# Cross-attention over 77 context tokens with layer norms and residual

A Trainium2 kernel in Tile, and a series of changes to it. Each change is traced through the code, then its result is given.

The kernel walks 64 row tiles of 128 rows, four to each of 16 `x` groups, through a software pipeline in which step n turns tile n + 2, projects tile n, scores tile n - 1 and finishes older tiles. `prepare` folds the weights and the context into `mu`, `uw` and `vw` per batch; it is a generator, and each `next(steps)` traces one piece of it between the steps. TensorE transposes and multiplies into PSUM banks tagged `xt`, `h` and `y`, VectorE and ScalarE read them out, GpSimd computes the reciprocal roots and part of the final norm, and `nc.sync` issues the loads and stores. Softmax is handled in batches of four tiles, then of two and of one near the end. Tiles rotate through pools whose slots are freed after their last reader, and `in_program_order(tc)` pins every engine to the order of the code.

## The reference

~~~python
import numpy as np
import jax
import jax.numpy as jnp
def _softmax(x, axis=-1):
    return jax.nn.softmax(x, axis=axis)
def _gelu(x):
    return jax.nn.gelu(x, approximate=True)
def _silu(x):
    return jax.nn.silu(x)
def _sigmoid(x):
    return jax.nn.sigmoid(x)
def _layernorm(x, axis=-1, eps=1e-05):
    m = jnp.mean(x, axis=axis, keepdims=True)
    v = jnp.var(x, axis=axis, keepdims=True)
    return (x - m) / jnp.sqrt(v + eps)
def _scatter_add(tgt, idx, src, axis=0):
    return tgt.at[idx].add(src)
def _segment_sum(src, seg, n):
    return jax.ops.segment_sum(src, seg, n)
kernel_name = 'mk_xattn_seq_d1_seqx_r2_b31990'
def setup_inputs(seed: int=0):
    np.random.seed(seed)
    _w = jnp.asarray
    def _rec_inputs():
        import jax
        import jax.numpy as jnp
        _rk = jax.random.key(seed)
        x = -0.0003929 + 0.9999 * jax.random.normal(jax.random.fold_in(_rk, 1), (4, 2048, 512), jnp.float32)
        _lenS = 2048 - jax.random.randint(jax.random.fold_in(_rk, 7), (4,), 0, max(1, 2048 // 4) + 1, jnp.int32)
        _lenS2 = 77 - jax.random.randint(jax.random.fold_in(_rk, 8), (4,), 0, max(1, 77 // 4) + 1, jnp.int32)
        _ctx_768P = jax.random.normal(jax.random.fold_in(_rk, 11), (4, 16, 384), jnp.float32)
        _ctx_768c = jax.random.dirichlet(jax.random.fold_in(_rk, 511), 0.3 * jnp.ones((16,), jnp.float32), (4, 77))
        _ctx_768t = jnp.einsum('bsk,bkd->bsd', _ctx_768c, _ctx_768P)
        _ctx_768t = _ctx_768t * jax.lax.rsqrt(jnp.mean(jnp.square(_ctx_768t)) + 1e-12) * 0.953939
        ctx_768 = -5.15168e-05 + 0.999825 * (_ctx_768t + 0.3 * jax.random.normal(jax.random.fold_in(_rk, 611), (4, 77, 384), jnp.float32))
        return (x, ctx_768)
    x, ctx_768 = _rec_inputs()
    def _L0_xattn_setup():
        import jax, jax.numpy as jnp
        import numpy as np
        D_TEXT, D_AUDIO, D_HID = (512, 384, 512)
        EPS = 1e-05
        def layer_norm(x, gamma, beta):
            mu = jnp.mean(x, axis=-1, keepdims=True)
            var = jnp.mean(jnp.square(x - mu), axis=-1, keepdims=True)
            return (x - mu) * jax.lax.rsqrt(var + EPS) * gamma + beta
        key = jax.random.key(seed)
        ks = jax.random.split(key, 8)
        B, L, S = (16, 512, 1024)
        def xavier(k, shape):
            bound = np.sqrt(6.0 / (shape[0] + shape[1]))
            return jax.random.uniform(k, shape, jnp.float32, -bound, bound)
        return {'H_l': jax.random.normal(ks[0], (B, L, D_TEXT), jnp.float32), 'H_a': jax.random.normal(ks[1], (B, S, D_AUDIO), jnp.float32), 'W_text': xavier(ks[2], (D_TEXT, D_HID)), 'b_text': jnp.zeros((D_HID,), jnp.float32), 'W_audio': xavier(ks[3], (D_AUDIO, D_HID)), 'b_audio': jnp.zeros((D_HID,), jnp.float32), 'W_out': xavier(ks[4], (D_HID, D_HID)), 'b_out': jnp.zeros((D_HID,), jnp.float32), 'g1': jnp.ones((D_HID,), jnp.float32), 'beta1': jnp.zeros((D_HID,), jnp.float32), 'g2': jnp.ones((D_HID,), jnp.float32), 'beta2': jnp.zeros((D_HID,), jnp.float32), 'g_out': jnp.ones((D_HID,), jnp.float32), 'beta_out': jnp.zeros((D_HID,), jnp.float32)}
    _L0_xattn_all = _L0_xattn_setup()
    _L0_xattn_in = {k: v for k, v in _L0_xattn_all.items() if k in ('W_text', 'b_text', 'W_audio', 'b_audio', 'W_out', 'b_out', 'g1', 'beta1', 'g2', 'beta2', 'g_out', 'beta_out')}
    del _L0_xattn_all
    return {'x': x, 'ctx_768': ctx_768, 'L0_xattn_W_text': _L0_xattn_in['W_text'], 'L0_xattn_b_text': _L0_xattn_in['b_text'], 'L0_xattn_W_audio': _L0_xattn_in['W_audio'], 'L0_xattn_b_audio': _L0_xattn_in['b_audio'], 'L0_xattn_W_out': _L0_xattn_in['W_out'], 'L0_xattn_b_out': _L0_xattn_in['b_out'], 'L0_xattn_g1': _L0_xattn_in['g1'], 'L0_xattn_beta1': _L0_xattn_in['beta1'], 'L0_xattn_g2': _L0_xattn_in['g2'], 'L0_xattn_beta2': _L0_xattn_in['beta2'], 'L0_xattn_g_out': _L0_xattn_in['g_out'], 'L0_xattn_beta_out': _L0_xattn_in['beta_out']}
def reference(x, ctx_768, L0_xattn_W_text, L0_xattn_b_text, L0_xattn_W_audio, L0_xattn_b_audio, L0_xattn_W_out, L0_xattn_b_out, L0_xattn_g1, L0_xattn_beta1, L0_xattn_g2, L0_xattn_beta2, L0_xattn_g_out, L0_xattn_beta_out):
    import jax
    import jax.numpy as jnp
    def _L0_xattn_ref(H_l, H_a, W_text, b_text, W_audio, b_audio, W_out, b_out, g1, beta1, g2, beta2, g_out, beta_out):
        import jax, jax.numpy as jnp
        import numpy as np
        D_TEXT, D_AUDIO, D_HID = (512, 384, 512)
        EPS = 1e-05
        def layer_norm(x, gamma, beta):
            mu = jnp.mean(x, axis=-1, keepdims=True)
            var = jnp.mean(jnp.square(x - mu), axis=-1, keepdims=True)
            return (x - mu) * jax.lax.rsqrt(var + EPS) * gamma + beta
        text_p = jnp.einsum('bld,dh->blh', H_l, W_text) + b_text
        audio_p = jnp.einsum('bsd,dh->bsh', H_a, W_audio) + b_audio
        Q = layer_norm(text_p, g1, beta1)
        K = layer_norm(audio_p, g2, beta2)
        V = audio_p
        scale = 1.0 / np.sqrt(D_HID).astype(np.float32)
        scores = jnp.einsum('blh,bsh->bls', Q, K) * scale
        alpha = jax.nn.softmax(scores, axis=-1)
        H_hyper = jnp.einsum('bls,bsh->blh', alpha, V)
        H_hyper = jnp.einsum('blh,hk->blk', H_hyper, W_out) + b_out
        return layer_norm(H_hyper + H_l, g_out, beta_out)
    x = _L0_xattn_ref(x, ctx_768, L0_xattn_W_text, L0_xattn_b_text, L0_xattn_W_audio, L0_xattn_b_audio, L0_xattn_W_out, L0_xattn_b_out, L0_xattn_g1, L0_xattn_beta1, L0_xattn_g2, L0_xattn_beta2, L0_xattn_g_out, L0_xattn_beta_out)
    return x
_drawn_inputs = setup_inputs
def setup_inputs(seed=0):
    import zlib
    import numpy as np
    out = dict(_drawn_inputs(seed))
    spreads = {'L0_xattn_b_text': (0.0, 0.431),
     'L0_xattn_b_audio': (0.0, 0.1),
     'L0_xattn_b_out': (0.0, 0.1),
     'L0_xattn_g1': (1.0, 0.2),
     'L0_xattn_beta1': (0.0, 0.413),
     'L0_xattn_g2': (1.0, 0.2),
     'L0_xattn_beta2': (0.0, 0.8),
     'L0_xattn_g_out': (1.0, 0.2),
     'L0_xattn_beta_out': (0.0, 0.1)}
    factors = {}
    for name, (base, spread) in spreads.items():
        noise = np.random.default_rng([zlib.crc32(name.encode()), seed]).standard_normal(out[name].shape)
        drawn = base * np.exp(spread * noise) if base else spread * noise
        out[name] = jnp.asarray(drawn.astype(out[name].dtype))
    for name, factor in factors.items():
        out[name] = (out[name] * factor).astype(out[name].dtype)
    return out
~~~

## The kernel

This version passes the check below.

~~~python
import math
from contextlib import ExitStack
import concourse.bass as bass
import concourse.tile as tile
from concourse import mybir
from concourse.masks import make_identity
from concourse._compat import with_exitstack
F32 = mybir.dt.float32
AF = mybir.ActivationFunctionType
ALU = mybir.AluOpType
AX = mybir.AxisListType
P = 128
EPS = 1e-5
def in_program_order(tc):
    last = {}
    for i in tc.nc.cur_bb.bb.instructions:
        if i.engine in last:
            tc.add_manual_dep(
                i,
                last[i.engine],
                mybir.DependencyInfo(mybir.DependencyClass.NoSync, mybir.DependencyReason.DATA),
                reason="program order",
            )
        last[i.engine] = i.name
@with_exitstack
def tile_xattn(
    ctx: ExitStack,
    tc: tile.TileContext,
    x: bass.AP,
    ctx_768: bass.AP,
    w_text: bass.AP,
    b_text: bass.AP,
    w_audio: bass.AP,
    b_audio: bass.AP,
    w_out: bass.AP,
    b_out: bass.AP,
    g1: bass.AP,
    beta1: bass.AP,
    g2: bass.AP,
    beta2: bass.AP,
    g_out: bass.AP,
    beta_out: bass.AP,
    out: bass.AP,
):
    nc = tc.nc
    B, L, D = x.shape
    S, DA = ctx_768.shape[1:]
    H = w_text.shape[1]
    ND, NA, NH = D // P, DA // P, H // P
    T = 4
    NG = L // (T * P)
    scale = 1.0 / math.sqrt(H)
    const = ctx.enter_context(tc.tile_pool(name="const", bufs=1))
    prep = ctx.enter_context(tc.tile_pool(name="prep", bufs=1))
    batch = ctx.enter_context(tc.tile_pool(name="batch", bufs=1))
    xio = ctx.enter_context(tc.tile_pool(name="xio", bufs=5))
    scrap = ctx.enter_context(tc.tile_pool(name="scrap", bufs=1))
    soft = ctx.enter_context(tc.tile_pool(name="soft", bufs=4))
    work = ctx.enter_context(tc.tile_pool(name="work", bufs=3))
    zs = ctx.enter_context(tc.tile_pool(name="zs", bufs=14))
    small = ctx.enter_context(tc.tile_pool(name="small", bufs=14))
    ps2 = ctx.enter_context(tc.tile_pool(name="ps2", bufs=2, space=bass.MemoryType.PSUM))
    def bank(tag, name):
        return ps2.tile([P, 4, P], F32, tag=tag, name=name)
    S1 = S + 1
    Y0 = P - S1
    YD = P
    def ypair(name):
        return ps2.tile([P, 8 * P], F32, tag="y", name=name)
    def load(name, shape, src):
        t = const.tile(shape, F32, name=name)
        nc.sync.dma_start(out=t, in_=src)
        return t
    cad = ctx_768.rearrange("b s d -> (b s) d")
    ca = {0: [load("ca0", [S, DA], cad[:S])]}
    wc = const.tile([P, ND, H], F32, name="wc")
    wcd = w_text.rearrange("(k p) h -> p k h", p=P)
    nc.sync.dma_start(out=wc[:, :2], in_=wcd[:, :2])
    nc.sync.dma_start(out=wc[:, 2:], in_=wcd[:, 2:])
    wa = load("wa", [P, NA, H], w_audio.rearrange("(k p) h -> p k h", p=P))
    ba = load("ba", [P, H], b_audio.partition_broadcast(P))
    vec_rows = const.tile([3 * NH, P], F32, name="vec_rows")
    for i, v in enumerate((g1, g2, beta2)):
        nc.sync.dma_start(
            out=vec_rows[i * NH : (i + 1) * NH, :], in_=v.rearrange("(j p) -> j p", p=P)
        )
    bc = load("bc", [P, H], b_text.partition_broadcast(P))
    groups = [(b, g) for b in range(B) for g in range(NG)]
    xs = {}
    def load_x(i):
        if i < len(groups):
            b, g = groups[i]
            t = xio.tile([P, T, D], F32, tag="x", name=f"x_{i}")
            nc.sync.dma_start(
                out=t,
                in_=x[b, g * T * P : (g + 1) * T * P, :].rearrange("(t p) d -> p t d", p=P),
            )
            xs[i] = t
    load_x(0)
    be1 = load("be1", [P, H], beta1.partition_broadcast(P))
    wo = load("wo", [P, NH, H], w_out.rearrange("(k p) h -> p k h", p=P))
    bo = load("bo", [P, H], b_out.partition_broadcast(P))
    load_x(1)
    ca[1] = [
        load(f"ca{r}", [min(P, B * S - r), DA], cad[r : min(r + P, B * S)]) for r in range(S, B * S, P)
    ]
    go = load("go", [P, H], g_out.partition_broadcast(P))
    beo = load("beo", [P, H], beta_out.partition_broadcast(P))
    ident = const.tile([P, P], F32, name="ident")
    make_identity(nc, ident)
    mhalf = const.tile([P, T], F32, name="mhalf")
    nc.gpsimd.memset(mhalf, -0.5)
    warm = const.tile([P, T], F32, name="warm")
    nc.scalar.activation(warm, mhalf, AF.Exp)
    pw = [ypair(f"wct_ps_{i}") for i in range(2)]
    def keep_warm(n):
        for i in range(n):
            nc.tensor.transpose(pw[1][:, (i % 4) * P : (i % 4 + 1) * P], ident, ident)
    def rsqrt(dst, v):
        nc.gpsimd.tensor_tensor(dst, v, mhalf[: v.shape[0], : v.shape[1]], ALU.pow)
    wct = const.tile([P, NH, D], F32, name="wct")
    bct = const.tile([P, NH, P], F32, name="bct")
    be1t = const.tile([P, NH, P], F32, name="be1t")
    vec = const.tile([P, 3 * NH], F32, name="vec")
    mu = [const.tile([P, ND, S1 + D], F32, name=f"mu_{i}") for i in range(2)]
    made, later = {}, {}
    def flat(t):
        return t.rearrange("p k q -> p (k q)")
    def prepare(batches, last_columns):
        b0, nb = batches[0], len(batches)
        N = nb * S
        N1 = N + last_columns
        blocks = [slice(r, min(r + P, N)) for r in range(0, N, P)]
        va, kn, mvs, krs = [], [], [], []
        def keyed_tile(name, chunks, n):
            t = prep.tile([P, chunks * (B - 1) * S], F32, name=f"{name}_{b0}", tag=name)
            return t[:, : chunks * n].rearrange("p (k n) -> p k n", n=n)
        cat = keyed_tile("cat", NA, N)
        vat = keyed_tile("vat", NH, N)
        kt = keyed_tile("kt", NH, N)
        kg = keyed_tile("kg", NH, N1)
        def turned_rows(rows, src, tag):
            n = rows.stop - rows.start
            pt = bank("xt", f"{tag}_ps_{b0}_{rows.start}")
            for k in range(src.shape[1] // P):
                nc.tensor.transpose(
                    pt[:, k, :n], src[:n, k * P : (k + 1) * P], ident[:n, :n]
                )
            return pt[:, : src.shape[1] // P, :n]
        def product(rows, keys, weights, tag, m):
            n = rows.stop - rows.start
            pv = flat(bank("h", f"{tag}_ps_{b0}_{rows.start}"))
            for k in range(m):
                nc.tensor.matmul(
                    pv[:n, :],
                    lhsT=keys[:, k, rows],
                    rhs=weights[:, k, :],
                    start=(k == 0),
                    stop=(k == m - 1),
                )
            return pv[:n, :]
        for i, rows in enumerate(blocks):
            pt = turned_rows(rows, ca[b0][i], "cat")
            yield
            nc.scalar.copy(cat[:, :, rows], pt)
        yield
        def statistics(i, pv):
            n = pv.shape[0]
            va.append(prep.tile([P, H], F32, name=f"va_{b0}_{i}", tag=f"va{i}"))
            nc.vector.tensor_tensor(va[i][:n], pv, ba[:n], ALU.add)
            st = prep.tile([P, 6], F32, name=f"kst_{b0}_{i}", tag=f"kst{i}")
            nc.vector.bn_stats(st[:n], va[i][:n])
            mvs.append(prep.tile([P, 2], F32, name=f"kmv_{b0}_{i}", tag=f"kmv{i}"))
            nc.vector.bn_aggr(mvs[i][:n], st[:n])
            krs.append(prep.tile([P, 1], F32, name=f"kr_{b0}_{i}", tag=f"kr{i}"))
            nc.vector.tensor_scalar_add(krs[i][:n], mvs[i][:n, 1:2], EPS)
            rsqrt(krs[i][:n], krs[i][:n])
        def normed(i, n):
            kn.append(prep.tile([P, H], F32, name=f"kn_{b0}_{i}", tag=f"kn{i}"))
            nc.vector.tensor_scalar(
                kn[i][:n], va[i][:n], mvs[i][:n, 0:1], krs[i][:n], ALU.subtract, ALU.mult
            )
        for i, rows in enumerate(blocks):
            pv = product(rows, cat, wa, "va", NA)
            yield
            if i:
                normed(i - 1, P)
            statistics(i, pv)
        yield
        normed(len(blocks) - 1, pv.shape[0])
        for i, rows in enumerate(blocks):
            pt = turned_rows(rows, va[i], "vat")
            yield
            nc.scalar.copy(vat[:, :, rows], pt)
            pt = turned_rows(rows, kn[i], "kt")
            yield
            if last_columns:
                nc.vector.tensor_copy(kg[:, :, N:N1], bct[:, :, 0:1])
            for j in range(NH):
                nc.scalar.activation(
                    kt[:, j, rows],
                    pt[:, j, :],
                    AF.Identity,
                    scale=vec[:, NH + j : NH + j + 1],
                    bias=vec[:, 2 * NH + j : 2 * NH + j + 1],
                )
                nc.vector.tensor_scalar(
                    kg[:, j, rows], kt[:, j, rows], vec[:, j : j + 1], None, ALU.mult
                )
        yield
        per = min(ND, 4 * P // N1)
        for k0 in range(0, ND, per):
            pm = flat(bank("h", f"m_ps_{b0}_{k0}"))
            for k in range(k0, min(k0 + per, ND)):
                c = (k - k0) * N1
                for j in range(NH):
                    nc.tensor.matmul(
                        pm[:, c : c + N1],
                        lhsT=wct[:, j, k * P : (k + 1) * P],
                        rhs=kg[:, j, :],
                        start=(j == 0),
                        stop=(j == NH - 1),
                    )
            yield
            ks = slice(k0, min(k0 + per, ND))
            pm = pm[:, : per * N1].rearrange("p (k n) -> p k n", n=N1)
            for i, b in enumerate(batches):
                if b > 1:
                    later[b] = later.get(b) or batch.tile([P, ND, S], F32, name=f"m_{b}", tag=f"m{b}")
                m = later[b] if b > 1 else mu[b][:, :, :S]
                nc.scalar.copy(m[:, ks, :], pm[:, :, i * S : (i + 1) * S])
            if last_columns:
                nc.scalar.mul(mu[b0][:, ks, S:S1], pm[:, :, N:N1], 2.0)
        uws = [batch.tile([P, 2, S1], F32, name=f"uw_{b}", tag=f"uw{b}") for b in batches]
        vws = [batch.tile([P, H], F32, name=f"vw_{b0}_{i}", tag=f"vw{b0}_{i}") for i in range(len(blocks))]
        pu = flat(bank("xt", f"uw_ps_{b0}"))
        for i, (rows, keys, n) in enumerate(((bct, kg, N1), (be1t, kt, N))):
            for j in range(NH):
                nc.tensor.matmul(
                    pu[:, i * N1 : i * N1 + n],
                    lhsT=rows[:, j, :],
                    rhs=keys[:, j, :],
                    start=(j == 0),
                    stop=(j == NH - 1),
                )
        if nb == 1:
            by_batch = [vws[0][:S]]
        else:
            by_batch = [vws[0][:S]] + [
                batch.tile([S, H], F32, name=f"vw_{b}", tag=f"vwb{b}") for b in batches[1:]
            ]
        for b, uw, vw in zip(batches, uws, by_batch):
            made[b] = mu[b % 2], uw, vw
        yield
        for i, uw in enumerate(uws):
            for v in range(2):
                nc.vector.tensor_copy(uw[:, v, :S], pu[:, v * N1 + i * S : v * N1 + (i + 1) * S])
        if last_columns:
            nc.vector.tensor_scalar_add(uws[0][:, 0, S:], pu[:, N:N1], H * EPS)
        else:
            for uw in uws:
                nc.vector.tensor_copy(uw[:, 0, S:], made[0][1][:, 0, S:])
        for i, rows in enumerate(blocks):
            pv = product(rows, vat, wo, "vw", NH)
            yield
            nc.vector.tensor_tensor(vws[i][: pv.shape[0]], pv, bo[: pv.shape[0]], ALU.add)
        if nb > 1:
            for i, vw in list(enumerate(by_batch))[1:]:
                lo, hi = i * S, (i + 1) * S
                for r, rows in enumerate(blocks):
                    a, z = max(lo, rows.start), min(hi, rows.stop)
                    if a < z:
                        nc.sync.dma_start(
                            out=vw[a - lo : z - lo], in_=vws[r][a - rows.start : z - rows.start]
                        )
    NT = len(groups) * T
    turned = {}
    def turn(n):
        i, t = divmod(n, T)
        if n < NT:
            pt = bank("xt", f"xt_ps_{n}")
            for k in range(ND):
                nc.tensor.transpose(pt[:, k, :], xs[i][:, t, k * P : (k + 1) * P], ident)
            xt = work.tile([P, ND, P], F32, name=f"xt_{n}", tag="xt")
            nc.scalar.copy(xt, pt)
            turned[n] = xt
    END = NT - 20
    batches, start = [], 0
    for size in [T] * (END // T) + [2] * 6 + [1] * 8:
        batches.append(range(start, start + size))
        start += size
    batch_of = {n: tiles for tiles in batches for n in tiles}
    def by_vector(n):
        return n >= NT - 4 or n % 2 == (n < END)
    ys, state = {}, {}
    class Batch:
        def __init__(self, tiles):
            f, self.tiles, self.m = tiles[0], tiles, len(tiles)
            self.uw, self.vw = made[groups[f // T][0]][1:]
            self.e = soft.tile([P, T, S1], F32, name=f"e_{f}", tag="e")
            def columns(name):
                return small.tile([P, T], F32, name=f"{name}_{f}", tag=name)
            self.ss, self.rs, self.mx, self.inv = map(columns, ("ss", "rs", "mx", "inv"))
            self.sz, self.sq, self.ro, self.nm = map(columns, ("sz", "sq", "ro", "nm"))
            self.z = {}
    def of(n):
        tiles = batch_of[n]
        f = tiles[0]
        if f not in state:
            state[f] = Batch(tiles)
        return state[f], slice(n - f, n - f + 1)
    def project(n):
        mub = made[groups[n // T][0]][0]
        xt = turned.pop(n)
        y = ypair(f"y_{n}")
        for k in reversed(range(ND)):
            w = S1 + min(k + 1, ND - 1) * P
            nc.tensor.matmul(
                y[:, Y0 : Y0 + w],
                lhsT=xt[:, k, :],
                rhs=mub[:, k, :w],
                start=(k == ND - 1),
                stop=(k == 0),
            )
            if k == ND - 1:
                nc.tensor.matmul(
                    y[:, Y0 + w : Y0 + w + P],
                    lhsT=xt[:, k, :],
                    rhs=mub[:, k, w : w + P],
                    start=True,
                    stop=True,
                )
        ys[n] = y
    def score(n):
        i, t = divmod(n, T)
        y = ys.pop(n)
        s, c = of(n)
        e = s.e[:, n - s.tiles[0], :]
        nc.vector.tensor_tensor(e, y[:, Y0:YD], s.uw[:, 0, :], ALU.add)
        junk = scrap.tile([P, D], F32, name=f"junk_{n}", tag="junk")
        nc.vector.tensor_tensor_reduce(
            out=junk,
            in0=y[:, YD : YD + D],
            in1=xs[i][:, t, :],
            scale=1.0,
            scalar=e[:, S:S1],
            op0=ALU.mult,
            op1=ALU.add,
            accum_out=s.ss[:, c],
        )
    def row_scale(s):
        rs = s.rs[:, : s.m]
        nc.gpsimd.tensor_scalar(rs, s.ss[:, : s.m], H * EPS, None, ALU.max)
        rsqrt(rs, rs)
    def scale_scores(s):
        for q in range(s.m):
            e = s.e[:, q, :S]
            nc.vector.scalar_tensor_tensor(
                e, e, s.rs[:, q : q + 1], s.uw[:, 1, :S], ALU.mult, ALU.add
            )
        nc.vector.tensor_reduce(s.mx[:, : s.m], s.e[:, : s.m, :S], AX.X, ALU.max, negate=True)
    def exponential(s):
        for q in range(s.m):
            c = slice(q, q + 1)
            e = s.e[:, q, :S]
            nc.scalar.activation(e, e, AF.Exp, bias=s.mx[:, c], accum_out=s.inv[:, c])
    def turn_weights(s):
        nc.vector.reciprocal(s.inv[:, : s.m], s.inv[:, : s.m])
        f = s.tiles[0]
        pe = bank("xt", f"et_ps_{f}")
        for q in range(s.m):
            nc.tensor.transpose(pe[:S, q, :], s.e[:, q, :S], ident)
        s.et = soft.tile([S, T, P], F32, name=f"et_{f}", tag="et")
        nc.scalar.copy(s.et[:, : s.m, :], pe[:S, : s.m, :])
    def apply(n):
        s, c = of(n)
        s.h = getattr(s, "h", {})
        s.h[n] = flat(bank("h", f"h_{n}"))
        nc.tensor.matmul(
            s.h[n], lhsT=s.et[:, n - s.tiles[0], :], rhs=s.vw, start=True, stop=True
        )
    def residual(n):
        i, t = divmod(n, T)
        s, c = of(n)
        z = s.z[n] = zs.tile([P, H], F32, name=f"z_{n}", tag="z")
        nc.vector.scalar_tensor_tensor(
            z, s.h.pop(n), s.inv[:, c], xs[i][:, t, :], ALU.mult, ALU.add, accum_out=s.sz[:, c]
        )
    def squares(n):
        s, c = of(n)
        junk = scrap.tile([P, H], F32, name=f"sqj_{n}", tag="sqj")
        nc.scalar.activation(
            junk, s.z[n], AF.Square, bias=s.sz[:, c], scale=-float(H), accum_out=s.sq[:, c]
        )
        if n == s.tiles[-1]:
            m = s.m
            nc.gpsimd.tensor_scalar(
                s.ro[:, :m], s.sq[:, :m], float(H) ** -3, EPS, ALU.mult, ALU.add
            )
            rsqrt(s.ro[:, :m], s.ro[:, :m])
            nc.scalar.mul(s.nm[:, :m], s.sz[:, :m], -1.0 / H)
    def store(n):
        rows = out.rearrange("b l d -> (b l) d")
        nc.sync.dma_start(out=rows[n * P : (n + 1) * P, :], in_=of(n)[0].z[n])
    def norm_on_vector(n):
        s, c = of(n)
        z = s.z[n]
        nc.vector.scalar_tensor_tensor(z, z, s.nm[:, c], go, ALU.add, ALU.mult)
        nc.vector.scalar_tensor_tensor(z, z, s.ro[:, c], beo, ALU.mult, ALU.add)
        store(n)
    def norm_shift(s):
        f = s.tiles[0]
        s.no = small.tile([P, T], F32, name=f"no_{f}", tag="no")
        nc.vector.tensor_tensor(s.no[:, : s.m], s.nm[:, : s.m], s.ro[:, : s.m], ALU.mult)
    def norm_elsewhere(n):
        s, c = of(n)
        z = s.z[n]
        nc.scalar.activation(z, z, AF.Identity, bias=s.no[:, c], scale=s.ro[:, c])
        yield
        nc.gpsimd.tensor_tensor(z, z, go, ALU.mult)
        yield
        nc.gpsimd.tensor_tensor(z, z, beo, ALU.add)
        store(n)
    steps = prepare([0], 1)
    keep_warm(12)
    next(steps)
    keep_warm(24)
    next(steps)
    next(steps)
    nmean = const.tile([P, ND], F32, name="nmean")
    for k in range(ND):
        nc.vector.tensor_reduce(nmean[:, k : k + 1], wc[:, k, :], AX.X, ALU.add)
        nc.vector.tensor_scalar_mul(nmean[:, k : k + 1], nmean[:, k : k + 1], -1.0 / H)
        if k % 2:
            nc.scalar.activation(
                wc[:, k, :], wc[:, k, :], AF.Identity, bias=nmean[:, k : k + 1], scale=1.0
            )
        else:
            nc.vector.tensor_scalar(wc[:, k, :], wc[:, k, :], nmean[:, k : k + 1], None, ALU.add)
    for j in range(NH):
        pt = pw[j % 2][:, (j // 2) * D : (j // 2 + 1) * D]
        for k in range(ND):
            nc.tensor.transpose(
                pt[:, k * P : (k + 1) * P], wc[:, k, j * P : (j + 1) * P], ident
            )
        if j == 1:
            next(steps)
        (nc.vector.tensor_copy if j % 2 else nc.scalar.copy)(wct[:, j, :], pt)
    pt = bank("h", "vec_ps")
    nc.tensor.transpose(pt[:, 0, : 3 * NH], vec_rows, ident[: 3 * NH, : 3 * NH])
    nc.vector.tensor_copy(vec, pt[:, 0, : 3 * NH])
    bmean = const.tile([P, 1], F32, name="bmean")
    nc.vector.tensor_reduce(bmean, bc, AX.X, ALU.add)
    nc.vector.tensor_scalar_mul(bmean, bmean, 1.0 / H)
    nc.vector.tensor_scalar(bc, bc, bmean, None, ALU.subtract)
    next(steps)
    pg = [ypair(f"g_ps_{i}") for i in range(2)]
    def gram(k):
        n = (k + 1) * P
        p = pg[k % 2][:, (k // 2) * D : (k // 2) * D + n]
        for j in range(NH):
            nc.tensor.matmul(
                p,
                lhsT=wct[:, j, k * P : (k + 1) * P],
                rhs=wct[:, j, :n],
                start=(j == 0),
                stop=(j == NH - 1),
            )
        u = mu[0][:, k, S1 : S1 + n]
        if k:
            nc.scalar.mul(u[:, : n - P], p[:, : n - P], 2.0)
        nc.vector.tensor_copy(u[:, n - P :], p[:, n - P :])
        nc.gpsimd.tensor_copy(mu[1][:, k, S1 : S1 + n], u)
    for k in range(ND - 1):
        gram(k)
    next(steps)
    for src, dst, f in ((bc, bct, 1.0), (be1, be1t, scale)):
        pt = bank("h", "rows_ps")
        for j in range(NH):
            nc.tensor.transpose(pt[:, j, :], src[:, j * P : (j + 1) * P], ident)
        nc.scalar.mul(dst, pt, f)
    next(steps)
    gram(ND - 1)
    turn(0)
    turn(1)
    next(steps)
    next(steps)
    at = {}
    for tiles in batches:
        at[tiles[-1]] = tiles[0]
    to_apply, applied, to_square, to_norm, elsewhere, on_vector = [], [], [], [], [], []
    def ending(n, sizes):
        return [state[at[n]]] if n in at and len(batch_of[n]) in sizes else []
    def squared(tiles):
        for q in tiles:
            squares(q)
            if q == batch_of[q][-1]:
                to_norm.extend(batch_of[q])
    n = 0
    while n < NT or to_apply or applied or to_square or to_norm or elsewhere or on_vector or n < NT + 3:
        i, t = divmod(n, T)
        more = n >= END
        tail = n >= NT
        if not tail:
            b, g = groups[i]
            if t == 0:
                load_x(i + 2)
            if n == 2:
                steps = prepare(list(range(1, B)), 0)
                nc.gpsimd.tensor_copy(mu[1][:, :, S:S1], mu[0][:, :, S:S1])
            if t == 1 and g == 1 and b + 1 in later:
                nc.gpsimd.tensor_copy(mu[(b + 1) % 2][:, :, :S], later[b + 1])
            turn(n + 2)
        for s in ending(n - 3, (2,)) + ending(n - 2, (1,)):
            turn_weights(s)
            to_apply += s.tiles
        if not tail:
            project(n)
        if n <= NT and n:
            score(n - 1)
        if tail:
            for s in ending(n - 1, (1,)):
                row_scale(s)
        for p in elsewhere:
            next(p)
        if not tail:
            for s in ending(n - 1, (1, 2, 4)):
                row_scale(s)
        if tail:
            for q in applied:
                residual(q)
        late = ending(n - 1, (1,))
        early = ending(n - 2, (2, 4))
        for s in late if tail else early:
            scale_scores(s)
        ready = to_norm[: 2 if tail or more and n % 4 == 2 else 1]
        del to_norm[: len(ready)]
        if tail:
            squared(to_square)
            for s in late:
                exponential(s)
            squared(applied)
            applied = []
        else:
            squared(to_square)
        to_square = []
        new = []
        for q in ready:
            if not by_vector(q):
                s = of(q)[0]
                if not hasattr(s, "no"):
                    norm_shift(s)
                new.append(norm_elsewhere(q))
                next(new[-1])
        if not tail:
            for s in early:
                exponential(s)
        for p in elsewhere:
            next(p, None)
        elsewhere = new
        if tail:
            for p in elsewhere:
                for _ in p:
                    pass
            elsewhere = []
        for s in ending(n - 3, (4,)):
            turn_weights(s)
        for q in applied:
            residual(q)
        to_square += applied
        on_vector += [q for q in ready if by_vector(q)]
        while on_vector and (not tail or on_vector[0] <= n - 5):
            norm_on_vector(on_vector.pop(0))
        applied = to_apply[: 2 if tail or more and n % 4 == 0 else 1]
        del to_apply[: len(applied)]
        for q in applied:
            apply(q)
        for s in ending(n - 3, (4,)):
            to_apply += s.tiles
        if not tail:
            for s in late:
                scale_scores(s)
                exponential(s)
        next(steps, None)
        n += 1
    in_program_order(tc)
_INS = ["x", "ctx_768"] + [
    "L0_xattn_" + n
    for n in (
        "W_text", "b_text", "W_audio", "b_audio", "W_out", "b_out",
        "g1", "beta1", "g2", "beta2", "g_out", "beta_out",
    )
]
_OUTS = [((4, 2048, 512), "float32")]
def kernel(**inputs):
    import numpy as _np
    import concourse.bacc as _bacc
    import concourse.tile as _tile
    from concourse import mybir as _mybir
    from concourse.bass_utils import run_bass_kernel_spmd as _run
    nc = _bacc.Bacc("TRN2", target_bir_lowering=False, num_devices=1)
    arrays, args = {}, []
    for name in _INS:
        a = _np.ascontiguousarray(inputs[name])
        arrays[f"in_{name}_dram"] = a
        args.append(nc.dram_tensor(f"in_{name}_dram", a.shape, _mybir.dt.from_np(a.dtype), kind="ExternalInput").ap())
    for i, (shape, dtype) in enumerate(_OUTS):
        dt = _mybir.dt.from_np(_np.dtype(dtype))
        args.append(nc.dram_tensor(f"out_{i}_dram", shape, dt, kind="ExternalOutput").ap())
    with _tile.TileContext(nc) as tc:
        tile_xattn(tc, *args)
    r = _run(nc, [arrays], core_ids=[0])
    got = tuple(r.results[0][f"out_{i}_dram"] for i in range(len(_OUTS)))
    return got[0]
~~~

## The check

Each version is built for the chip and then run in the instruction-level simulator with its race detector on. The run must end, and the outputs must be finite and agree with the reference within bounds. A version can fail by a data race (a PSUM bank conflict among them), a semaphore race, a deadlock, NaN or inf, wrong values, a read of memory that it has not written, or a refusal by the build. The simulator fills memory that was never written with NaN and refuses most reads of bytes that still belong to an earlier tile. Tile gives a tile its slot at its first write; tiles of one tag take their slots in the order in which the code first writes them, while other ready work may be reordered; a deadlock over slots is found when the kernel is built.

## Change 1, to the kernel above

This one passes the check and is taken as given; a later change starts from it.

~~~diff
--- before.py
+++ after.py
@@ -57,7 +57,7 @@
     scrap = ctx.enter_context(tc.tile_pool(name="scrap", bufs=1))
     soft = ctx.enter_context(tc.tile_pool(name="soft", bufs=4))
     work = ctx.enter_context(tc.tile_pool(name="work", bufs=3))
-    zs = ctx.enter_context(tc.tile_pool(name="zs", bufs=14))
+    zs = ctx.enter_context(tc.tile_pool(name="zs", bufs=11))
     small = ctx.enter_context(tc.tile_pool(name="small", bufs=14))
     ps2 = ctx.enter_context(tc.tile_pool(name="ps2", bufs=2, space=bass.MemoryType.PSUM))
     def bank(tag, name):
~~~

## Change 2, on top of change 1

~~~diff
--- before.py
+++ after.py
@@ -53,7 +53,8 @@
     const = ctx.enter_context(tc.tile_pool(name="const", bufs=1))
     prep = ctx.enter_context(tc.tile_pool(name="prep", bufs=1))
     batch = ctx.enter_context(tc.tile_pool(name="batch", bufs=1))
-    xio = ctx.enter_context(tc.tile_pool(name="xio", bufs=5))
+    xio = ctx.enter_context(tc.tile_pool(name="xio", bufs=4))
+    xqs = ctx.enter_context(tc.tile_pool(name="xqs", bufs=3))
     scrap = ctx.enter_context(tc.tile_pool(name="scrap", bufs=1))
     soft = ctx.enter_context(tc.tile_pool(name="soft", bufs=4))
     work = ctx.enter_context(tc.tile_pool(name="work", bufs=3))
@@ -62,6 +63,8 @@
     ps2 = ctx.enter_context(tc.tile_pool(name="ps2", bufs=2, space=bass.MemoryType.PSUM))
     def bank(tag, name):
         return ps2.tile([P, 4, P], F32, tag=tag, name=name)
+    R = 32
+    Q = P // R
     S1 = S + 1
     Y0 = P - S1
     YD = P
@@ -86,7 +89,7 @@
         )
     bc = load("bc", [P, H], b_text.partition_broadcast(P))
     groups = [(b, g) for b in range(B) for g in range(NG)]
-    xs = {}
+    xs, xq = {}, {}
     def load_x(i):
         if i < len(groups):
             b, g = groups[i]
@@ -96,11 +99,24 @@
                 in_=x[b, g * T * P : (g + 1) * T * P, :].rearrange("(t p) d -> p t d", p=P),
             )
             xs[i] = t
+    def spread_x(i):
+        if i < len(groups):
+            t = xqs.tile([P, Q, T, P], F32, tag="xq", name=f"xq_{i}")
+            for a in range(Q):
+                src = xs[i][a * R : (a + 1) * R].rearrange("j t (k q i) -> j q (t k) i", q=Q, i=R)
+                for q in range(Q):
+                    nc.sync.dma_start(
+                        out=t[q * R : (q + 1) * R, a].rearrange("j t (k i) -> j (t k) i", i=R),
+                        in_=src[:, q],
+                    )
+            xq[i] = t
     load_x(0)
+    spread_x(0)
     be1 = load("be1", [P, H], beta1.partition_broadcast(P))
     wo = load("wo", [P, NH, H], w_out.rearrange("(k p) h -> p k h", p=P))
     bo = load("bo", [P, H], b_out.partition_broadcast(P))
     load_x(1)
+    spread_x(1)
     ca[1] = [
         load(f"ca{r}", [min(P, B * S - r), DA], cad[r : min(r + P, B * S)]) for r in range(S, B * S, P)
     ]
@@ -278,11 +294,11 @@
     def turn(n):
         i, t = divmod(n, T)
         if n < NT:
-            pt = bank("xt", f"xt_ps_{n}")
-            for k in range(ND):
-                nc.tensor.transpose(pt[:, k, :], xs[i][:, t, k * P : (k + 1) * P], ident)
             xt = work.tile([P, ND, P], F32, name=f"xt_{n}", tag="xt")
-            nc.scalar.copy(xt, pt)
+            nc.vector.transpose(
+                xt.rearrange("p k (a j) -> p a k j", j=R),
+                xq[i][:, :, t].rearrange("p a (k i) -> p a k i", i=R),
+            )
             turned[n] = xt
     END = NT - 20
     batches, start = [], 0
@@ -505,6 +521,8 @@
             b, g = groups[i]
             if t == 0:
                 load_x(i + 2)
+            if t == 2:
+                spread_x(i + 2)
             if n == 2:
                 steps = prepare(list(range(1, B)), 0)
                 nc.gpsimd.tensor_copy(mu[1][:, :, S:S1], mu[0][:, :, S:S1])
~~~

The change replaces `turn`'s TensorE transposes with a VectorE 32×32 block transpose of `xq` tiles that `spread_x` fills from `xs`, with three `xqs` buffers and four `xio` buffers. Two things are to be checked: whether `load_x(i + 2)` can wait for its `x` slot without holding back a `store` that `residual` needs, and whether all pools together fit in a partition of SBUF.

With four `x` buffers `load_x(i + 2)`, in step 4i, takes the slot of group i - 2, last read by `residual(4i - 5)` in step 4i + 3. That residual writes the `z` slot of tile 4i - 16, whose `store` is issued in step 4i - 2, ahead of the load on `nc.sync`. The `turn` before it on VectorE reads `xq` of group i + 1, also spread in step 4i - 2. No circle forms here.

SBUF is counted per partition, each tile rounded up to 32 bytes. `const` takes 71,808 bytes, `prep` 22,304, `batch` 15,296, four `x` tiles 32,768, three `xq` tiles of 8,192 each 24,576, `scrap` 4,096, `soft` 13,184, `work` 6,144 and eleven `z` tiles 22,528. That is 212,704.

The Trainium skill's SBUF page gives 224 KiB less 16 KiB of descriptor scratch, 212,992 bytes. `small`, opened after `zs`, has nine tags of fourteen 32-byte buffers, 4,032 bytes, and at most 288 remain. The pool `small` cannot be placed, so the build refuses the kernel.

Verdict: the build refuses it.

Result: the version was refused by the build.

~~~text
ValueError: Not enough space for pool "small" with 3.9375 kb per partition, max_allocated=0 in MemoryType.SB. There was 0.125 kb per partition left
  Pool allocated at kernel.py:62
  line 629, in kernel: tile_xattn(tc, *args)
~~~

## Change 3, to the kernel above

~~~diff
--- before.py
+++ after.py
@@ -53,7 +53,8 @@
     const = ctx.enter_context(tc.tile_pool(name="const", bufs=1))
     prep = ctx.enter_context(tc.tile_pool(name="prep", bufs=1))
     batch = ctx.enter_context(tc.tile_pool(name="batch", bufs=1))
-    xio = ctx.enter_context(tc.tile_pool(name="xio", bufs=5))
+    xio = ctx.enter_context(tc.tile_pool(name="xio", bufs=4))
+    xqs = ctx.enter_context(tc.tile_pool(name="xqs", bufs=2))
     scrap = ctx.enter_context(tc.tile_pool(name="scrap", bufs=1))
     soft = ctx.enter_context(tc.tile_pool(name="soft", bufs=4))
     work = ctx.enter_context(tc.tile_pool(name="work", bufs=3))
~~~

The change lowers `xio` from five buffers to four and opens a two-buffer pool `xqs` from which no tile is drawn. Two things are to be checked: whether the `residual` reads that free the slot for `load_x(i + 2)` depend on no `store` queued behind that load on `nc.sync`, and whether the `xqs` pool without tiles is accepted by the build.

`load_x(i + 2)` is issued in step 4i and with four buffers takes the slot of group i - 2, tiles 4i - 8 to 4i - 5. `residual(q)` falls in step q + 8, so the last read of that group is in step 4i + 3, and stores from tile 4i - 14 on queue behind the waiting load. `residual(4i - 5)` itself writes the `z` slot of tile 4i - 19, stored in step 4i - 6. The `turn` in step 4i + 3 reads group i + 1, loaded in step 4i - 4. Both stand ahead of the load on `nc.sync`. After `END`, the loads in steps 44, 48 and 52 wait for residuals 39, 43 and 47, which reuse the slots of tiles 25, 29 and 33, stored in steps 38, 42 and 46. The residuals run and the load proceeds.

A pool's bytes are its tags times `bufs` times the largest tile of each tag. No line calls `xqs.tile`, so `xqs` has no tag and claims zero bytes, while `xio` falls from 40,960 to 32,768. All pools together take 198,304 bytes, fewer than before.

Verdict: it passes the check.

Result: the version passed the check.

## Change 4, on top of change 3

This one passes the check and is taken as given; a later change starts from it.

~~~diff
--- before.py
+++ after.py
@@ -54,7 +54,7 @@
     prep = ctx.enter_context(tc.tile_pool(name="prep", bufs=1))
     batch = ctx.enter_context(tc.tile_pool(name="batch", bufs=1))
     xio = ctx.enter_context(tc.tile_pool(name="xio", bufs=4))
-    xqs = ctx.enter_context(tc.tile_pool(name="xqs", bufs=2))
+    xqs = ctx.enter_context(tc.tile_pool(name="xqs", bufs=3))
     scrap = ctx.enter_context(tc.tile_pool(name="scrap", bufs=1))
     soft = ctx.enter_context(tc.tile_pool(name="soft", bufs=4))
     work = ctx.enter_context(tc.tile_pool(name="work", bufs=3))
~~~

## Change 5, on top of change 3

~~~diff
--- before.py
+++ after.py
@@ -58,11 +58,13 @@
     scrap = ctx.enter_context(tc.tile_pool(name="scrap", bufs=1))
     soft = ctx.enter_context(tc.tile_pool(name="soft", bufs=4))
     work = ctx.enter_context(tc.tile_pool(name="work", bufs=3))
-    zs = ctx.enter_context(tc.tile_pool(name="zs", bufs=14))
+    zs = ctx.enter_context(tc.tile_pool(name="zs", bufs=11))
     small = ctx.enter_context(tc.tile_pool(name="small", bufs=14))
     ps2 = ctx.enter_context(tc.tile_pool(name="ps2", bufs=2, space=bass.MemoryType.PSUM))
     def bank(tag, name):
         return ps2.tile([P, 4, P], F32, tag=tag, name=name)
+    R = 32
+    Q = P // R
     S1 = S + 1
     Y0 = P - S1
     YD = P
@@ -87,7 +89,7 @@
         )
     bc = load("bc", [P, H], b_text.partition_broadcast(P))
     groups = [(b, g) for b in range(B) for g in range(NG)]
-    xs = {}
+    xs, xq = {}, {}
     def load_x(i):
         if i < len(groups):
             b, g = groups[i]
@@ -97,11 +99,24 @@
                 in_=x[b, g * T * P : (g + 1) * T * P, :].rearrange("(t p) d -> p t d", p=P),
             )
             xs[i] = t
+    def spread_x(i):
+        if i < len(groups):
+            t = xqs.tile([P, Q, T, P], F32, tag="xq", name=f"xq_{i}")
+            for a in range(Q):
+                src = xs[i][a * R : (a + 1) * R].rearrange("j t (k q i) -> j q (t k) i", q=Q, i=R)
+                for q in range(Q):
+                    nc.sync.dma_start(
+                        out=t[q * R : (q + 1) * R, a].rearrange("j t (k i) -> j (t k) i", i=R),
+                        in_=src[:, q],
+                    )
+            xq[i] = t
     load_x(0)
+    spread_x(0)
     be1 = load("be1", [P, H], beta1.partition_broadcast(P))
     wo = load("wo", [P, NH, H], w_out.rearrange("(k p) h -> p k h", p=P))
     bo = load("bo", [P, H], b_out.partition_broadcast(P))
     load_x(1)
+    spread_x(1)
     ca[1] = [
         load(f"ca{r}", [min(P, B * S - r), DA], cad[r : min(r + P, B * S)]) for r in range(S, B * S, P)
     ]
@@ -279,11 +294,11 @@
     def turn(n):
         i, t = divmod(n, T)
         if n < NT:
-            pt = bank("xt", f"xt_ps_{n}")
-            for k in range(ND):
-                nc.tensor.transpose(pt[:, k, :], xs[i][:, t, k * P : (k + 1) * P], ident)
             xt = work.tile([P, ND, P], F32, name=f"xt_{n}", tag="xt")
-            nc.scalar.copy(xt, pt)
+            nc.vector.transpose(
+                xt.rearrange("p k (a j) -> p a k j", j=R),
+                xq[i][:, :, t].rearrange("p a (k i) -> p a k i", i=R),
+            )
             turned[n] = xt
     END = NT - 20
     batches, start = [], 0
@@ -506,6 +521,8 @@
             b, g = groups[i]
             if t == 0:
                 load_x(i + 2)
+            if t == 2:
+                spread_x(i + 2)
             if n == 2:
                 steps = prepare(list(range(1, B)), 0)
                 nc.gpsimd.tensor_copy(mu[1][:, :, S:S1], mu[0][:, :, S:S1])
~~~

The change has `spread_x` copy `xs` into two rotating `xq` tiles, makes `turn` a VectorE block transpose of them, and lowers `zs` to 11 buffers. Two things are to be checked: whether the last `turn` reading `xq[i]` precedes `spread_x(i + 2)` at `t == 2`, and whether the `nc.sync` queue, with `load_x` waiting for one of four `x` slots, still lets every `z` slot be freed.

`turn(n + 2)` runs in step n, so tile 4i + 3, the last of group i, is turned in step 4i + 1. `spread_x(i + 2)` is traced at `t == 2`, step 4i + 2, and reuses the slot of `xq[i]`; its last reader, on VectorE, is already ahead of it in the code. `xq` holds x row a·32 + j, column k·128 + q·32 + i at partition q·32 + j, so the block transpose places that column at partition q·32 + i of chunk k, the layout `project` reads.

`load_x(i + 2)` in step 4i waits for `residual(4i - 5)` in step 4i + 3, and the spread waits behind it. That residual needs the `z` slot of tile 4i - 16, stored in step 4i - 2, ahead of the load. The `turn` before it reads `xq[i + 1]`, spread in step 4i - 2. After `END` the loads in steps 44, 48 and 52 wait for residuals 39, 43 and 47, which need tiles 28, 32 and 36, stored in steps 42, 46 and 49. Every `z` slot is freed. The pools total 208,544 bytes, under 208 KiB.

Verdict: it passes the check.

Result: the version passed the check.

## Change 6, on top of change 3

~~~diff
--- before.py
+++ after.py
@@ -58,11 +58,14 @@
     scrap = ctx.enter_context(tc.tile_pool(name="scrap", bufs=1))
     soft = ctx.enter_context(tc.tile_pool(name="soft", bufs=4))
     work = ctx.enter_context(tc.tile_pool(name="work", bufs=3))
-    zs = ctx.enter_context(tc.tile_pool(name="zs", bufs=14))
+    zs = ctx.enter_context(tc.tile_pool(name="zs", bufs=11))
     small = ctx.enter_context(tc.tile_pool(name="small", bufs=14))
+    ps1 = ctx.enter_context(tc.tile_pool(name="ps1", bufs=1, space=bass.MemoryType.PSUM))
     ps2 = ctx.enter_context(tc.tile_pool(name="ps2", bufs=2, space=bass.MemoryType.PSUM))
     def bank(tag, name):
-        return ps2.tile([P, 4, P], F32, tag=tag, name=name)
+        return (ps2 if tag == "h" else ps1).tile([P, 4, P], F32, tag=tag, name=name)
+    R = 32
+    Q = P // R
     S1 = S + 1
     Y0 = P - S1
     YD = P
~~~

The change moves the `xt` PSUM tag into a one-buffer pool `ps1`, keeps `h` and `y` in `ps2`, and lowers `zs` to 11 buffers. Two things are to be checked: whether each `z` slot is stored before `residual` needs it again, and whether every `xt` bank that `prepare` fills before a `yield` can be read out before `turn` or `turn_weights` writes that bank, given each engine's program order.

`residual(4i - 5)`, which frees the `x` slot for `load_x(i + 2)`, writes the `z` slot of tile 4i - 16. That tile is stored in step 4i - 2, before the load in step 4i, so eleven `z` buffers close no circle.

At n == 2 `prepare(list(range(1, B)), 0)` is made, and the closing `next(steps, None)` has TensorE transpose the first block of `ca[1]` into the only `xt` bank, then yields. Its reader, `nc.scalar.copy(cat[:, :, rows], pt)`, is traced by the next `next(steps, None)`, at the end of step 3. Earlier in step 3, `turn(n + 2)` asks for an `xt` bank and puts `nc.scalar.copy(xt, pt)` on ScalarE.

The transposes of `turn` wait for the one slot. The slot waits for the `cat` copy. The `cat` copy stands behind the copy of `turn` on ScalarE, fixed by `in_program_order(tc)`. That copy waits for the transposes. TensorE stops there, no `residual` runs, and `load_x(i + 2)` at i == 2 finds all four `x` slots held. The build reports a deadlock.

Verdict: it deadlocks.

Result: the version deadlocked.

~~~text
DeadlockException: Deadlock detected!
Tile x_4_566 (needed by I-567, InstDMACopy from kernel.py::98) is waiting for a slot of tag 'x' of pool 'xio' (bufs=4); all of that tag's slots are held by x_0_106, x_1_114, x_2_346, x_3_441.
Tile xt_ps_5_420 (needed by I-421, InstMatmult from kernel.py::287) is waiting for a slot of tag 'xt' of pool 'ps1' (bufs=1); all of that tag's slots are held by cat_ps_1_0_416.
If the tiles on a line above must be live at the same time, raise bufs= for their tag or give some of them another tag.
  line 614, in kernel: with _tile.TileContext(nc) as tc:
~~~

## Change 7, on top of change 4

~~~diff
--- before.py
+++ after.py
@@ -63,6 +63,8 @@
     ps2 = ctx.enter_context(tc.tile_pool(name="ps2", bufs=2, space=bass.MemoryType.PSUM))
     def bank(tag, name):
         return ps2.tile([P, 4, P], F32, tag=tag, name=name)
+    R = 32
+    Q = P // R
     S1 = S + 1
     Y0 = P - S1
     YD = P
@@ -87,14 +89,23 @@
         )
     bc = load("bc", [P, H], b_text.partition_broadcast(P))
     groups = [(b, g) for b in range(B) for g in range(NG)]
-    xs = {}
+    xs, xq = {}, {}
     def load_x(i):
         if i < len(groups):
             b, g = groups[i]
+            rows = x[b, g * T * P : (g + 1) * T * P, :]
+            t = xqs.tile([P, T, Q, P], F32, tag="xq", name=f"xq_{i}")
+            for q in range(Q):
+                for a in range(T * Q):
+                    nc.sync.dma_start(
+                        out=t[q * R : (q + 1) * R, a // Q, a % Q].rearrange("j (k i) -> j k i", i=R),
+                        in_=rows[a * R : (a + 1) * R].rearrange("j (k q i) -> q j k i", q=Q, i=R)[q],
+                    )
+            xq[i] = t
             t = xio.tile([P, T, D], F32, tag="x", name=f"x_{i}")
             nc.sync.dma_start(
                 out=t,
-                in_=x[b, g * T * P : (g + 1) * T * P, :].rearrange("(t p) d -> p t d", p=P),
+                in_=rows.rearrange("(t p) d -> p t d", p=P),
             )
             xs[i] = t
     load_x(0)
@@ -279,11 +290,11 @@
     def turn(n):
         i, t = divmod(n, T)
         if n < NT:
-            pt = bank("xt", f"xt_ps_{n}")
-            for k in range(ND):
-                nc.tensor.transpose(pt[:, k, :], xs[i][:, t, k * P : (k + 1) * P], ident)
             xt = work.tile([P, ND, P], F32, name=f"xt_{n}", tag="xt")
-            nc.scalar.copy(xt, pt)
+            nc.vector.transpose(
+                xt.rearrange("p k (a j) -> p a k j", j=R),
+                xq[i][:, t].rearrange("p a (k i) -> p a k i", i=R),
+            )
             turned[n] = xt
     END = NT - 20
     batches, start = [], 0
~~~

The change makes `load_x` also fill an `xq` tile from DRAM with sixty-four DMAs, and makes `turn` a VectorE 32×32 transpose of it. Two things are to be checked: whether the blocks in `xq` transpose into the `xt` layout that `project` reads, and whether three `xq` tiles, four `x` tiles and fourteen `z` tiles fit in SBUF beside the other pools.

For each q and a, `load_x` puts row a·32 + j, column k·128 + q·32 + i of the group at partition q·32 + j, position `[a // Q, a % Q]`, offset k·32 + i. Row tile t is `a // Q`, so `xq[i][:, t]` holds its four row blocks. The 32×32 transpose swaps j and i and gives `xt` partition q·32 + i, chunk k, row (a % Q)·32 + j. `project` reads exactly that, so the layout holds.

In the version it starts from `xqs` drew no tile and took no bytes. Now three tiles of 8,192 bytes take 24,576 of each partition. With tiles rounded to 32 bytes, `const` takes 71,808, `prep` 22,304, `batch` 15,296, `xio` 32,768, `scrap` 4,096, `soft` 13,184 and `work` 6,144. The pools opened before `zs` add up to 190,176.

The Trainium skill's SBUF page leaves 208 KiB, 212,992 bytes, after the descriptor scratch, so at most 22,816 remain. `zs` asks for fourteen tiles of 2,048 bytes, 28,672. It does not fit, and the build refuses the pool before `small` is reached.

Verdict: the build refuses it.

Result: the version was refused by the build.

~~~text
ValueError: Not enough space for pool "zs" with 28 kb per partition, max_allocated=0 in MemoryType.SB. There was 22.125 kb per partition left
  Pool allocated at kernel.py:61
  line 623, in kernel: tile_xattn(tc, *args)
~~~

## Change 8, on top of change 5

~~~diff
--- before.py
+++ after.py
@@ -54,7 +54,7 @@
     prep = ctx.enter_context(tc.tile_pool(name="prep", bufs=1))
     batch = ctx.enter_context(tc.tile_pool(name="batch", bufs=1))
     xio = ctx.enter_context(tc.tile_pool(name="xio", bufs=4))
-    xqs = ctx.enter_context(tc.tile_pool(name="xqs", bufs=2))
+    xqs = ctx.enter_context(tc.tile_pool(name="xqs", bufs=3))
     scrap = ctx.enter_context(tc.tile_pool(name="scrap", bufs=1))
     soft = ctx.enter_context(tc.tile_pool(name="soft", bufs=4))
     work = ctx.enter_context(tc.tile_pool(name="work", bufs=3))
@@ -93,30 +93,26 @@
     def load_x(i):
         if i < len(groups):
             b, g = groups[i]
+            rows = x[b, g * T * P : (g + 1) * T * P, :]
+            t = xqs.tile([P, T, Q, P], F32, tag="xq", name=f"xq_{i}")
+            for q in range(Q):
+                for a in range(T * Q):
+                    nc.sync.dma_start(
+                        out=t[q * R : (q + 1) * R, a // Q, a % Q].rearrange("j (k i) -> j k i", i=R),
+                        in_=rows[a * R : (a + 1) * R].rearrange("j (k q i) -> q j k i", q=Q, i=R)[q],
+                    )
+            xq[i] = t
             t = xio.tile([P, T, D], F32, tag="x", name=f"x_{i}")
             nc.sync.dma_start(
                 out=t,
-                in_=x[b, g * T * P : (g + 1) * T * P, :].rearrange("(t p) d -> p t d", p=P),
+                in_=rows.rearrange("(t p) d -> p t d", p=P),
             )
             xs[i] = t
-    def spread_x(i):
-        if i < len(groups):
-            t = xqs.tile([P, Q, T, P], F32, tag="xq", name=f"xq_{i}")
-            for a in range(Q):
-                src = xs[i][a * R : (a + 1) * R].rearrange("j t (k q i) -> j q (t k) i", q=Q, i=R)
-                for q in range(Q):
-                    nc.sync.dma_start(
-                        out=t[q * R : (q + 1) * R, a].rearrange("j t (k i) -> j (t k) i", i=R),
-                        in_=src[:, q],
-                    )
-            xq[i] = t
     load_x(0)
-    spread_x(0)
     be1 = load("be1", [P, H], beta1.partition_broadcast(P))
     wo = load("wo", [P, NH, H], w_out.rearrange("(k p) h -> p k h", p=P))
     bo = load("bo", [P, H], b_out.partition_broadcast(P))
     load_x(1)
-    spread_x(1)
     ca[1] = [
         load(f"ca{r}", [min(P, B * S - r), DA], cad[r : min(r + P, B * S)]) for r in range(S, B * S, P)
     ]
@@ -297,7 +293,7 @@
             xt = work.tile([P, ND, P], F32, name=f"xt_{n}", tag="xt")
             nc.vector.transpose(
                 xt.rearrange("p k (a j) -> p a k j", j=R),
-                xq[i][:, :, t].rearrange("p a (k i) -> p a k i", i=R),
+                xq[i][:, t].rearrange("p a (k i) -> p a k i", i=R),
             )
             turned[n] = xt
     END = NT - 20
@@ -521,8 +517,6 @@
             b, g = groups[i]
             if t == 0:
                 load_x(i + 2)
-            if t == 2:
-                spread_x(i + 2)
             if n == 2:
                 steps = prepare(list(range(1, B)), 0)
                 nc.gpsimd.tensor_copy(mu[1][:, :, S:S1], mu[0][:, :, S:S1])
~~~

The change removes `spread_x`, has `load_x` fill `xq` straight from DRAM in a tile-major layout, and raises `xqs` to three buffers. Two things are to be checked: whether the SBUF total with three `xq` tiles, four `x` tiles and eleven `z` tiles stays within a partition, and whether `xq[i][:, t]` holds the blocks whose transpose gives `xt` as `project` reads it.

An `xq` tile `[P, T, Q, P]` in F32 is 8,192 bytes per partition, and three of them take 24,576. With every tile rounded up to 32 bytes, `const` takes 71,808, `prep` 22,304, `batch` 15,296, four `x` tiles 32,768, `scrap` 4,096, `soft` 13,184, `work` 6,144 and eleven `z` tiles 22,528. The pools through `zs` sum to 212,704; the version it starts from had 204,512 here.

The Trainium skill's SBUF page puts the space left by the descriptor scratch at 208 KiB, 212,992 bytes, so at most 288 remain. `small` has nine tags, `ss` through `nm` and `no`, each with fourteen buffers of 32 bytes: 4,032. The pool `small` cannot be placed.

The layout is in order: `a // Q` is the row tile and `a % Q` its 32-row block, so `xq[i][:, t]` holds column k·128 + q·32 + i at partition q·32 + j, and the block transpose moves it to partition q·32 + i of chunk k, as `project` reads it. The missing bytes alone make the build refuse the kernel.

Verdict: the build refuses it.

Result: the version was refused by the build.

~~~text
ValueError: Not enough space for pool "small" with 3.9375 kb per partition, max_allocated=0 in MemoryType.SB. There was 0.125 kb per partition left
  Pool allocated at kernel.py:62
  line 623, in kernel: tile_xattn(tc, *args)
~~~
